# Rework of the hand-over between the two diffusion steps: last-tile bisections, feedback-part prefetch, query/key projection order, look-ahead loads and coarse search

A Trainium2 kernel in raw Bass, reviewed for correctness before it was run.

## The reference

~~~python
import numpy as np
import jax
import jax.numpy as jnp
def _softmax(x, axis=-1):
    return jax.nn.softmax(x, axis=axis)
def _gelu(x):
    return jax.nn.gelu(x, approximate=True)
def _silu(x):
    return jax.nn.silu(x)
def _sigmoid(x):
    return jax.nn.sigmoid(x)
def _layernorm(x, axis=-1, eps=1e-05):
    m = jnp.mean(x, axis=axis, keepdims=True)
    v = jnp.var(x, axis=axis, keepdims=True)
    return (x - m) / jnp.sqrt(v + eps)
def _scatter_add(tgt, idx, src, axis=0):
    return tgt.at[idx].add(src)
def _segment_sum(src, seg, n):
    return jax.ops.segment_sum(src, seg, n)
kernel_name = 'mk_adj_preln_d2_adj_r2_d8d229'
def setup_inputs(seed: int=0):
    np.random.seed(seed)
    _w = jnp.asarray
    def _rec_inputs():
        import jax
        import jax.numpy as jnp
        _gk = jax.random.key(seed)
        x = -0.0002928 + 1 * jax.random.normal(jax.random.fold_in(_gk, 1), (3327, 256), jnp.float32)
        _a = jax.random.bernoulli(jax.random.fold_in(_gk, 2), 0.00120228, (3327, 3327))
        _a = jnp.logical_or(_a, jnp.eye(3327, dtype=bool))
        _af = _a.astype(jnp.float32)
        adj = _af
        return (x, adj)
    x, adj = _rec_inputs()
    def _L0_gnn_setup():
        import jax, jax.numpy as jnp
        import numpy as np
        N = 4096
        F_IN = 256
        F_OUT = 256
        DENSITY = 0.01
        key = jax.random.key(seed)
        k_x, k_adj, k_w, k_b = jax.random.split(key, 4)
        input_features = jax.random.normal(k_x, (N, F_IN), dtype=jnp.float32)
        adj = (jax.random.uniform(k_adj, (N, N)) < DENSITY).astype(jnp.float32)
        idx = jnp.arange(N)
        adj = adj.at[idx, idx].set(1.0)
        W = jax.random.normal(k_w, (F_IN, F_OUT), dtype=jnp.float32) / np.sqrt(F_IN)
        b = jax.random.normal(k_b, (F_OUT,), dtype=jnp.float32) * 0.01
        return {'input_features': input_features, 'adj': adj, 'W': W, 'b': b}
    _L0_gnn_all = _L0_gnn_setup()
    _L0_gnn_in = {k: v for k, v in _L0_gnn_all.items() if k in ('W', 'b')}
    del _L0_gnn_all
    def _L1_gnn_setup():
        import jax, jax.numpy as jnp
        import numpy as np
        N, D_IN, D_ATTN, STEPS, P_NUC, TAU = (2048, 256, 64, 2, 0.9, 1.0)
        LN_EPS = 1e-05
        def _xavier(key, shape):
            fan_in, fan_out = (shape[-2], shape[-1])
            lim = np.sqrt(6.0 / (fan_in + fan_out))
            return jax.random.uniform(key, shape, jnp.float32, -lim, lim)
        def _adj_from_feats(Xa, W1, W2, W3):
            Q = Xa @ W1
            K = Xa @ W3
            logits = Q @ W2 @ K.T / TAU
            idx = jnp.argsort(-logits, axis=1)
            vals = jnp.take_along_axis(logits, idx, axis=1)
            csum = jnp.cumsum(jax.nn.softmax(vals, axis=1), axis=1)
            k_i = jnp.sum(csum < P_NUC, axis=1) + 1
            ranks = jnp.arange(logits.shape[1])[None, :]
            keep_sorted = ranks < k_i[:, None]
            inv = jnp.argsort(idx, axis=1)
            keep = jnp.take_along_axis(keep_sorted, inv, axis=1)
            masked = jnp.where(keep, logits, -jnp.inf)
            return jax.nn.softmax(masked, axis=1)
        key = jax.random.key(seed)
        ks = jax.random.split(key, 9)
        return {'X': jax.random.normal(ks[0], (N, D_IN), jnp.float32), 'S': jax.random.uniform(ks[1], (N, N), jnp.float32), 'W1': _xavier(ks[2], (D_IN, D_ATTN)), 'W2': _xavier(ks[3], (D_ATTN, D_ATTN)), 'W3': _xavier(ks[4], (D_IN, D_ATTN)), 'U1': _xavier(ks[5], (STEPS, D_IN, D_IN)), 'U2': _xavier(ks[6], (STEPS, D_IN, D_IN)), 'U3': _xavier(ks[7], (STEPS, D_IN, D_IN)), 'gamma': jnp.ones((D_IN,), jnp.float32), 'beta': jnp.zeros((D_IN,), jnp.float32)}
    _L1_gnn_all = _L1_gnn_setup()
    _L1_gnn_in = {k: v for k, v in _L1_gnn_all.items() if k in ('W1', 'W2', 'W3', 'U1', 'U2', 'U3', 'gamma', 'beta')}
    del _L1_gnn_all
    return {'x': x, 'adj': adj, 'L0_gnn_W': _L0_gnn_in['W'], 'L0_gnn_b': _L0_gnn_in['b'], 'L1_gnn_W1': _L1_gnn_in['W1'], 'L1_gnn_W2': _L1_gnn_in['W2'], 'L1_gnn_W3': _L1_gnn_in['W3'], 'L1_gnn_U1': _L1_gnn_in['U1'], 'L1_gnn_U2': _L1_gnn_in['U2'], 'L1_gnn_U3': _L1_gnn_in['U3'], 'L1_gnn_gamma': _L1_gnn_in['gamma'], 'L1_gnn_beta': _L1_gnn_in['beta']}
def reference(x, adj, L0_gnn_W, L0_gnn_b, L1_gnn_W1, L1_gnn_W2, L1_gnn_W3, L1_gnn_U1, L1_gnn_U2, L1_gnn_U3, L1_gnn_gamma, L1_gnn_beta):
    import jax
    import jax.numpy as jnp
    def _L0_gnn_ref(input_features, adj, W, b):
        import jax, jax.numpy as jnp
        import numpy as np
        N = 4096
        F_IN = 256
        F_OUT = 256
        DENSITY = 0.01
        A = (adj != 0).astype(input_features.dtype)
        hidden = input_features @ W + b
        deg = jnp.sum(A, axis=0)
        return A @ hidden / deg[:, None]
    def _L1_gnn_ref(X, S, W1, W2, W3, U1, U2, U3, gamma, beta):
        import jax, jax.numpy as jnp
        import numpy as np
        N, D_IN, D_ATTN, STEPS, P_NUC, TAU = (2048, 256, 64, 2, 0.9, 1.0)
        LN_EPS = 1e-05
        def _xavier(key, shape):
            fan_in, fan_out = (shape[-2], shape[-1])
            lim = np.sqrt(6.0 / (fan_in + fan_out))
            return jax.random.uniform(key, shape, jnp.float32, -lim, lim)
        def _adj_from_feats(Xa, W1, W2, W3):
            Q = Xa @ W1
            K = Xa @ W3
            logits = Q @ W2 @ K.T / TAU
            idx = jnp.argsort(-logits, axis=1)
            vals = jnp.take_along_axis(logits, idx, axis=1)
            csum = jnp.cumsum(jax.nn.softmax(vals, axis=1), axis=1)
            k_i = jnp.sum(csum < P_NUC, axis=1) + 1
            ranks = jnp.arange(logits.shape[1])[None, :]
            keep_sorted = ranks < k_i[:, None]
            inv = jnp.argsort(idx, axis=1)
            keep = jnp.take_along_axis(keep_sorted, inv, axis=1)
            masked = jnp.where(keep, logits, -jnp.inf)
            return jax.nn.softmax(masked, axis=1)
        n = X.shape[0]
        S = S + jnp.eye(n, dtype=X.dtype)
        Rf = S / jnp.clip(S.sum(axis=1, keepdims=True), 1e-12)
        Rb = S / jnp.clip(S.sum(axis=0), 1e-12)[:, None]
        Xf, Xb, Xa = (X, X, X)
        Z = jnp.zeros_like(X)
        for s in range(STEPS):
            A = _adj_from_feats(Xa, W1, W2, W3)
            Xf = Rf @ Xf
            Xb = Rb @ Xb
            Xa = A @ Xa
            Z = Z + (Xf @ U1[s] + Xb @ U2[s] + Xa @ U3[s])
        Y = X + Z
        mu = Y.mean(axis=-1, keepdims=True)
        var = Y.var(axis=-1, keepdims=True)
        return (Y - mu) / jnp.sqrt(var + LN_EPS) * gamma + beta
    h = jnp.maximum(_layernorm(x, axis=-1), 0.0)
    x = x + _L0_gnn_ref(h, adj, L0_gnn_W, L0_gnn_b)
    h = jnp.maximum(_layernorm(x, axis=-1), 0.0)
    x = x + _L1_gnn_ref(h, adj, L1_gnn_W1, L1_gnn_W2, L1_gnn_W3, L1_gnn_U1, L1_gnn_U2, L1_gnn_U3, L1_gnn_gamma, L1_gnn_beta)
    return x
_drawn_inputs = setup_inputs
def setup_inputs(seed=0):
    import zlib
    import numpy as np
    out = dict(_drawn_inputs(seed))
    spreads = {'L1_gnn_gamma': (1.0, 0.2), 'L1_gnn_beta': (0.0, 0.1)}
    factors = {'L0_gnn_b': 4.508}
    for name, (base, spread) in spreads.items():
        noise = np.random.default_rng([zlib.crc32(name.encode()), seed]).standard_normal(out[name].shape)
        drawn = base * np.exp(spread * noise) if base else spread * noise
        out[name] = jnp.asarray(drawn.astype(out[name].dtype))
    for name, factor in factors.items():
        out[name] = (out[name] * factor).astype(out[name].dtype)
    return out
~~~

## The kernel before

This version passed the check below.

Parts that the change does not touch are left out, as marked.

~~~python
import math
import numpy as np
import concourse.bass as bass
from concourse import mybir
class Idx:
    def __init__(self, g, off, base=0, unroll=2):
        self.g, self.off, self.base, self.unroll = g, off, base, unroll
        self.static = isinstance(g, int)
        self.t = unroll * g + off
        self.n = unroll * g + (off + base)
        self.slot = off % 2
        self.third = off % 3
        self.use = unroll // 2 * g + (off + base) // 2
        self.use_here = unroll // 2 * g + off // 2
    def __add__(self, d):
        return Idx(self.g, self.off + d, self.base, self.unroll)
    def inside(self, tiles):
        return not self.static or 0 <= self.t < tiles
    def ring(self, per, c):
        s = per * (self.off + self.base) + c
        return s % 2, per * (self.unroll // 2) * self.g + s // 2
def gnn_program(nc, x, adj, W, b, W1, W2, W3, U1, U2, U3, gamma, beta, out):
    f32, f16, i32 = mybir.dt.float32, mybir.dt.float16, mybir.dt.int32
    ALU, ACT, AX = mybir.AluOpType, mybir.ActivationFunctionType, mybir.AxisListType
    P = 128
    N, D = x.shape
    DA = W2.shape[0]
    KD = D // P
    T = -(-N // P)
    NP = T * P
    LAST = N - (T - 1) * P
    EPS = 1e-5
    SCALE = 1024.0
    NUCLEUS = 0.9
    CW = 512
    HT = T // 2
    HW = HT * P
    LCH = [(c, min(CW, HW - c)) for c in range(0, HW, CW)]
    TCH = [(c, min(7, T - c)) for c in range(0, T, 7)]
    HCH = [(c, min(8, T - c)) for c in range(0, T, 8)]
    NT, NH = len(TCH), len(HCH)
    TAKES = [(q, 0, 2, w) for q, (c, w) in enumerate(LCH[:-1])] + [(len(LCH) - 1, 0, 1, LCH[-1][1]), (len(LCH) - 1, 1, 1, N - HW - LCH[-1][0])]
    NL, NM = len(TAKES), 2 * len(LCH)
    RANGE = math.log(N / (1 - NUCLEUS)) + 0.01
    ROUGH = (0, 3)
    BISECTIONS = (4, 3)
    ACT_BISECTIONS = (3, 3)
    EARLY_BISECTIONS = (0, 3)
    AIM = (6.0, 16.0)
    CUT_AIM = (6.0, 24.0)
    VERIFIED = (0, 1)
    SEGMENTS = (8, 16)
    SORTED = (24, 40)
    WSUB = (N + 1) // 4
    MARGIN = 0.45
    MOVES = []
    for rough, fine in zip(ROUGH, BISECTIONS):
        half = RANGE / 2 ** (rough + 1) + (MARGIN if rough else 0.0)
        MOVES.append([RANGE / 2 ** (e + 2) for e in range(rough)] + [half / 2 ** (e + 1) for e in range(fine)])
    GMAX, RMAX = max(SEGMENTS), max(SORTED)
    KMAX = 2 + max(b + v for b, v in zip(BISECTIONS, VERIFIED)) + 1
    MOST = max(ACT_BISECTIONS)
    FIRST_BISECTIONS = (0, 0)
    LEVELS = [[r + f if r == 0 else 0] + [r + a] * (T - 1) for r, f, a in zip(ROUGH, FIRST_BISECTIONS, ACT_BISECTIONS)]
    def levels_before(q, t):
        return sum(LEVELS[v][w] for v in range(q + 1) for w in range(t % 3, T if v < q else t, 3))
    fill = {}
    FEW_ROUNDS = 4
    MORE_ROUNDS = 24
    ALL_ROUNDS = -(-N // 8)
    LOOKS = 3
    BIG = 2.0 ** 40
    TAKE = 6
    assert T == 2 * HT and NT == len(LCH) == 4
    links = {}
    adjT_d = nc.dram_tensor("adjT_d", [T, P, T * P], f16, kind="Internal").ap()
    q_d = nc.dram_tensor("q_d", [2, T, DA, P], f32, kind="Internal").ap()
    x1_d = nc.dram_tensor("x1_d", [P, T * D], f32, kind="Internal").ap()
    y_d = nc.dram_tensor("y_d", [T, P, D], f32, kind="Internal").ap()
    fb_d = nc.dram_tensor("fb_d", [T, P, 4 * D], f16, kind="Internal").ap()
    xa_d = nc.dram_tensor("xa_d", [T, P, D], f32, kind="Internal").ap()
    def sb(name, shape, dt):
        return nc.alloc_sbuf_tensor(name, shape, dt)
    sem_names = {}
    def sem(name):
        if name not in sem_names:
            sem_names[name] = nc.alloc_semaphore(name)
# ... lines 88 to 117 left out
    GROUPS = [(t, min(4, e - t)) for b, e in ((0, HT), (HT, T)) for t in range(b, e, 4)]
# ... lines 119 to 191 left out
    pairs = [nc.alloc_psum_tensor(f"banks{2 * i}", [P, 2 * CW], f32) for i in range(4)]
    bank = [pairs[i // 2][:, i % 2 * CW:(i % 2 + 1) * CW] for i in range(8)]
    pt_ps = [pairs[1], pairs[0]]
    def key_tiles(s, t, n):
        h = t // HT
        c = (s * HT + t - h * HT) * P
# ... lines 198 to 200 left out
    class Chain:
        def __init__(self, eng, name, base=0):
            self.eng, self.sem, self.base, self.count = eng, sem(name), base, 0
        def link(self, ins, hold=False):
            self.count += 1
            ins.then_inc(self.sem, 1)
            self.eng.wait_ge(self.sem, self.base + self.count)
            if hold:
                nc.vector.memset(tick[:, 0:1], 0.0)
# ... lines 210 to 212 left out
        def wait(self):
            self.eng.wait_ge(self.sem, self.base + self.count)
        def all_done(self):
            self.eng.wait_ge(self.sem, self.base + self.count)
            nc.vector.memset(tick[:, 0:1], 0.0)
    def inverse_deviation(dve, call, name, base, scale, t0, t1):
# ... lines 219 to 235 left out
    AHEAD = 6
# ... lines 237 to 273 left out
    OUT_GROUPS = [(t, 6) for t in range(0, T - 2, 6)]
# ... lines 275 to 281 left out
    DVE_SPLIT = [t for t in range(T) if t % 5 in (1, 3)]
    ACT_SPLIT = [t for t in range(T) if t not in DVE_SPLIT]
    def bc(v):
        return v.partition_broadcast(P)
    XH = T // 2
    with nc.Block() as block:
        @block.sync
        def _(sp):
# ... lines 290 to 298 left out
            sp.dma_start(w1_sb[:, :, :], W1.rearrange("(k p) n -> p k n", p=P)).then_inc(sem("w_loaded"), 16)
            sp.dma_start(wqk_sb[:, :, DA:2 * DA], W3.rearrange("(k p) n -> p k n", p=P)).then_inc(sem("w_loaded"), 16)
            sp.dma_start(w2_sb, W2).then_inc(sem("w_loaded"), 16)
            def body(i):
# ... lines 303 to 339 left out
        def _(act):
            act.wait_ge(sem("w1t_psum"), 1)
            nc.scalar.activation(w1t_sb[:, :, :].rearrange("p k c -> p (k c)"), bank[4][0:DA, 0:KD * P], ACT.Copy).then_inc(sem("w1t"), 1)
            act.wait_ge(sem("wq_psum"), 1)
            nc.scalar.activation(wqk_sb[:, :, 0:DA], bank[5][:, 0:KD * DA].rearrange("p (k c) -> p k c", c=DA), ACT.Copy).then_inc(sem("wq"), 1)
            act.wait_ge(sem("adj_pad"), 2)
            def body(i):
# ... lines 347 to 370 left out
            for q, t in enumerate(ACT_SPLIT):
# ... lines 372 to 375 left out
                act.wait_ge(sem("split_normed"), q + 1)
                nc.scalar.activation(parts[:, t, 0:D], xo_sb[q % 2][:, :], ACT.Copy).then_inc(sem("split_hi"), 1)
            adj_sweep(act, body)
        @block.vector
        def _(dve):
# ... lines 381 to 427 left out
            for q in range(0, len(DVE_SPLIT), 2):
# ... lines 429 to 435 left out
                for u, t in two:
                    nc.vector.scalar_tensor_tensor(out=parts[:, t, D:2 * D], in0=xf_sb[u][:, :], scalar=0.0, in1=parts[:, t, 0:D],
                                                   op0=ALU.max, op1=ALU.subtract).then_inc(sem("split_lo_v"), 1)
                dve.wait_ge(sem("split_lo_v"), q + len(two))
            adj_sweep(dve, body)
        @block.tensor
        def _(pe):
# ... lines 443 to 453 left out
            def body(i):
# ... lines 455 to 471 left out
                if i.inside(T):
                    if i.static and i.t == 0:
                        pe.wait_ge(sem("split_lo"), len(ACT_SPLIT))
                        pe.wait_ge(sem("split_lo_v"), len(DVE_SPLIT))
                    pe.wait_ge(sem2("at_ready")[i.slot], NH * (i.use + 1))
                    pe.wait_ge(sem2("agg_sum")[i.slot], i.use)
# ... lines 478 to 490 left out
    with nc.Block() as block:
        @block.sync
        def _(sp):
# ... lines 494 to 497 left out
            for g, (t0, n) in enumerate(GROUPS):
# ... lines 499 to 501 left out
                if g == 2:
                    sp.wait_ge(sem2("q_stored")[0], 16)
                    for m in range(2):
                        for h in range(2):
                            sp.dma_start(qs[m][h * DA:(h + 1) * DA, :], q_d[0, m]).then_inc(sem2("step_q_loaded")[m], 16)
            for u in range(2):
                sp.wait_ge(sem2("q_stored")[u], 16 * ((len(GROUPS) + 1 - u) // 2))
            sp.wait_ge(sem("x1_stored"), 16)
            sp.wait_ge(sem("u_loaded"), 48)
        @block.vector
        def _(dve):
# ... lines 513 to 523 left out
            for g, (t0, n) in enumerate(GROUPS):
                for t in range(t0, t0 + n):
                    dve.wait_ge(sem("hi_done"), t + 1)
                    nc.vector.scalar_tensor_tensor(out=parts[:, t, D:2 * D], in0=xa[:, t, :], scalar=SCALE,
                                                   in1=parts[:, t, 0:D], op0=ALU.mult, op1=ALU.subtract).then_inc(sem("lo_done"), 1)
                dve.wait_ge(sem("qk_psum"), g + 1)
                if g >= 2:
                    dve.wait_ge(sem2("q_stored")[g % 2], 16 * (g // 2))
                nc.vector.tensor_copy(q4[g % 2][:, 0:n * P], bank[4 + g % 2][0:DA, 0:n * P]).then_inc(sem("q_out"), 1)
                nc.vector.tensor_copy(key_tiles(0, t0, n), bank[4 + g % 2][DA:2 * DA, 0:n * P]).then_inc(sem("k_out"), 1)
        @block.gpsimd
        def _(pool):
# ... lines 536 to 541 left out
        def _(act):
            layernorm_sqrt(act, 1, 0, HT)
            act.wait_ge(sem("ln_ready"), 2)
            def turned(g):
                n = GROUPS[g][1] * P
                act.wait_ge(sem("XT_psum"), g + 1)
                if g >= 2:
                    act.wait_ge(sem("qk_psum"), g - 1)
                for c in range(KD):
                    nc.scalar.activation(xT[g % 2][:, c, 0:n], bank[2 * (g % 2) + c][:, 0:n], ACT.Copy).then_inc(sem("XT"), 1)
            for g, (t0, n) in enumerate(GROUPS):
                if t0 + n == HT:
# ... lines 554 to 564 left out
        def _(pe):
            def turn(g):
                t0, n = GROUPS[g]
                pe.wait_ge(sem("xa_done"), t0 + n)
                if g >= 2:
                    pe.wait_ge(sem("XT"), KD * (g - 1))
                for c in range(KD):
                    for t in range(n):
# ... lines 573 to 575 left out
            for g, (t0, n) in enumerate(GROUPS):
                if g + 1 < len(GROUPS):
                    turn(g + 1)
                pe.wait_ge(sem("XT"), KD * (g + 1))
                if g >= 2:
                    pe.wait_ge(sem("q_out"), g - 1)
                    pe.wait_ge(sem("k_out"), g - 1)
                for c in range(KD):
                    last = nc.tensor.matmul(bank[4 + g % 2][:, 0:n * P], wqk_sb[:, c, :], xT[g % 2][:, c, 0:n * P],
                                            start=(c == 0), stop=(c == KD - 1))
                last.then_inc(sem("qk_psum"), 1)
    def diffusion_step(s):
        first = s == 0
        AB, EARLY, SUB = ACT_BISECTIONS[s], EARLY_BISECTIONS[s], ROUGH[s]
        G, R = SEGMENTS[s], SORTED[s]
# ... lines 591 to 604 left out
        with nc.Block() as block:
            @block.sync
            def _(sp):
                def body(i):
                    j, k = i + 1, i + -1
                    if j.inside(T):
                        after(sp, "sx_psum", j + -1)
                        sp.dma_start(at[j.slot][:, :, :].rearrange("p t c -> p (t c)"), adjT_d[dyn(j)])\
                            .then_inc(S2("at_loaded")[j.slot], 16)
                    for ahead in ((2, 3) if i.static and i.t == -2 else (3,)):
                        m = i + ahead
                        if first and T <= m.t < T + 2:
                            after(sp, "negmax", m + -1)
                            sp.wait_ge(S("qo_stored"), 16 * 2)
                            for h in range(2):
                                sp.dma_start(qs[m.slot][h * DA:(h + 1) * DA, :], q_d[1, m.t - T]).then_inc(S2("q_loaded")[m.slot], 16)
                        if m.inside(T) and m.t >= 2:
                            after(sp, "negmax", m + -1)
                            for h in range(2):
                                sp.dma_start(qs[m.slot][h * DA:(h + 1) * DA, :], q_d[s, dyn(m)]).then_inc(S2("q_loaded")[m.slot], 16)
                    if not first and i.static and i.t == -2:
                        for n, u in enumerate((U1, U2, U3)):
                            sp.dma_start(u_sb[:, n, :, :], u[s].rearrange("(k p) n -> p k n", p=P)).then_inc(S("u_loaded"), 16)
                        for h in range(2):
                            hs = slice(h * T // 2, (h + 1) * T // 2)
                            sp.dma_start(parts_fb[:, hs, :], fb_d[hs].rearrange("t p c -> p t c")).then_inc(S("fb_loaded"), 16)
                        sp.dma_start(xa[:, :, :], xa_d.rearrange("t p d -> p t d")).then_inc(S("xa_loaded"), 16)
                    if not first and i.inside(T):
                        sp.wait_ge(S2("y_stored")[i.slot], 16 * i.use)
                        sp.dma_start(y_sb[i.slot][:, :], y_d[dyn(i)]).then_inc(S2("y_loaded")[i.slot], 16)
                    if first and k.inside(T):
                        sp.wait_ge(S2("xo")[k.slot], k.use + 1)
                        sp.dma_start(xa_d[dyn(k)], xo_sb[k.slot][:, :]).then_inc(S2("xo_stored")[k.slot], 16)
                        sp.wait_ge(S2("fb_lo")[k.slot], 2 * (k.use + 1))
                        sp.dma_start(fb_d[dyn(k)], fb_sb[:, :]).then_inc(S2("fb_stored")[k.slot], 16)
                        sp.wait_ge(S("qk_done"), k.n + 1)
                        sp.dma_start(q_d[1, dyn(k)], qo[:, :]).then_inc(S("qo_stored"), 16)
                    if k.inside(T) and (first or not k.static or k.t < T - 2):
                        sp.wait_ge(S2("y_done")[k.slot], k.use + 1)
                        sp.dma_start(y_d[dyn(k)], y_sb[k.slot][:, :]).then_inc(S2("y_stored")[k.slot], 16)
                    if not first and i.static and i.t == T - 1:
                        sp.wait_ge(S("logits_psum"), NM * 2 * T)
                        sp.dma_start(gamma_bc, bc(gamma)).then_inc(sem("scale_in"), 16)
                        sp.dma_start(beta_bc, bc(beta)).then_inc(sem("scale_in"), 16)
                        sp.wait_ge(S("sx_psum"), 2 * T)
                        sp.dma_start(x1_in.rearrange("p t d -> p (t d)"), x1_d).then_inc(sem("x1_in"), 16)
                        for u in range(2):
# ... lines 652 to 655 left out
                if first:
                    sp.wait_ge(S("qo_stored"), 16 * T)
                    for u in range(2):
                        sp.wait_ge(S2("xo_stored")[u], 16 * (T // 2))
                        sp.wait_ge(S2("fb_stored")[u], 16 * (T // 2))
                    for u in range(2):
                        sp.wait_ge(S2("y_stored")[u], 16 * (T // 2))
                else:
# ... lines 664 to 670 left out
                    for r0, r1 in ((0, even), (even, LAST)):
                        if r1 > r0:
                            sp.dma_start(out[(T - 1) * P + r0:(T - 1) * P + r1, :], yall[r0:r1, T - 1, :]).then_inc(sem("out_stored"), 16)
                    sp.wait_ge(sem("out_stored"), 16 * (len(OUT_GROUPS) + (3 if LAST % 16 and LAST > 16 else 2)))
            @block.gpsimd
            def _(pool):
# ... lines 677 to 719 left out
                def body(i):
# ... lines 721 to 734 left out
                    if first and k.inside(T):
                        pool.wait_ge(S2("xfb")[k.slot], 2 * (k.use + 1))
                        pool.wait_ge(S2("fb_stored")[1 - k.slot], 16 * (k + 1).use)
                        ch.add(nc.gpsimd.tensor_copy(fb_sb[:, 0:D], xf_sb[k.slot][:, :]))
                        ch.link(nc.gpsimd.tensor_scalar(xk_sb[:, :], xb_sb[k.slot][:, :], kappa[:, :], None, ALU.mult))
# ... lines 740 to 754 left out
            def _(act):
                act.wait_ge(S("search_consts"), 1)
                STEPS = ((), (0, 1), (), (2, 3), (), (4, 5)) if first else ((), (4, 5), (6, 7), (8, 9), (), (11,))
# ... lines 758 to 764 left out
                def sums(j, n):
# ... lines 766 to 776 left out
                    if not second:
                        if signs:
                            act.wait_ge(signs["sem"], signs["count"])
                        nc.scalar.activation(junk_a[:, 0:w], pb[u][:, 0:w], ACT.Relu, scale=sign, bias=t, accum_out=over[u][:, 0:1])\
                            .then_inc(S("relu_sum"), 1)
                    else:
                        relus.count += 1
                        relus.wait()
                        nc.scalar.activation(junk_a[:, 0:w], pb[u][:, 0:w], ACT.Sign, scale=sign, bias=t, accum_out=over[u][:, 1:2])\
                            .then_inc(S3("sums")[u], 1)
                        signs.update({"sem": S3("sums")[u], "count": before + e + 1})
                def body(i):
                    j, k, m = i + 1, i + -1, i + 2
                    def own_turned(k):
                        act.wait_ge(S("xoT_psum"), k.n + 1)
                        nc.scalar.activation(zt[:, 4:6, :].rearrange("p k c -> p (k c)"), bank[4][:, D:2 * D], ACT.Copy).then_inc(S("xoT"), 1)
                    def queries_keys(q):
                        act.wait_ge(S("z_psum"), q.n + 1)
                        act.wait_ge(S("qo_stored"), 16 * q.n)
                        nc.scalar.activation(qo[:, :], bank[7][0:DA, D:D + P], ACT.Copy)
                        nc.scalar.activation(key_tiles(1, q.t, 1), bank[7][DA:2 * DA, D:D + P], ACT.Copy)\
                            .then_inc(S("qk_done"), 1)
                    for c, (t0, n) in enumerate(TCH):
                        if k.inside(T):
                            sl, use = k.ring(NT, c)
                            act.wait_ge(S2("pt_psum")[sl], use + 1)
                            act.wait_ge(S2("pt_used")[sl], use)
                            nc.scalar.activation(pt[sl][:, 0:n * P], pt_ps[sl][:, 0:n * P], ACT.Copy).then_inc(S2("pt")[sl], 1)
                        if first and c == NT - 1 and (k + -1).inside(T):
                            queries_keys(k + -1)
                        if not first and c == 1 and (k + -1).inside(T):
                            y = k + -1
                            act.wait_ge(S("z_psum"), y.n + 1)
                            if not y.static or y.t > 0:
                                act.wait_ge(S("y_sum"), y.t)
                            nc.scalar.activation(z_sb, bank[7][:, 0:D], ACT.Copy).then_inc(S("z_copy"), 1)
                        if j.inside(T):
                            for n in STEPS[c]:
# ... lines 815 to 827 left out
                            if m.t > 0:
                                exponentials(m)
                            for n in range(0, 2):
                                sums(m, n)
                        if j.inside(T):
                            sums(j, 10)
                    if k.inside(T):
                        act.wait_ge(S("fbT_psum"), k.n + 1)
                        act.wait_ge(S("z_psum"), k.n)
                        nc.scalar.activation(zt[:, 0:4, :].rearrange("p k c -> p (k c)"), bank[7][:, :], ACT.Copy,
                                             scale=(1.0 / SCALE if first else 1.0)).then_inc(S("fbT"), 1)
                        if not first:
                            own_turned(k)
                    if j.inside(T):
                        for n in STEPS[NT + 1]:
                            sums(j, n)
                    if first and k.inside(T):
                        own_turned(k)
                    if first and i.t == T + 1:
                        exponentials(nxt)
                    if m.inside(T):
                        if first:
                            exponentials(m)
                        else:
                            for n in range(2, 4):
                                sums(m, n)
                    if i.inside(T):
                        act.wait_ge(S("sx_psum"), i.n + 1)
                        if first:
                            for n, sc in enumerate((rinv, cinv)):
# ... lines 858 to 869 left out
            def _(dve):
                K = 2 + BISECTIONS[s]
# ... lines 872 to 885 left out
                def search(i):
# ... lines 887 to 892 left out
                        dve.sem_inc(S("p_ready"), 1)
                    dve.wait_ge(S("p_ready"), i.n + 1)
                    main = ch
                    AB = ACT_BISECTIONS[s]
                    if i.static and i.t == 0:
                        AB = FIRST_BISECTIONS[s]
                    for e in range(AB, BISECTIONS[s]):
                        if e < ACT_BISECTIONS[s]:
                            ch = Chain(dve, "step_fill", base=sum(fill.values()))
                        else:
                            ch = main
                        ch.link(nc.vector.scalar_tensor_tensor(out=below[:, 0:N], in0=p, scalar=th[:, 2 + e:3 + e], in1=p,
                                                               op0=ALU.is_ge, op1=ALU.mult, accum_out=ms[:, 2 + e:3 + e]))
                        if e < BISECTIONS[s] - 1:
                            d = MOVES[s][SUB + e]
                            up, down = math.exp(d), math.exp(-d)
                            ch.link(nc.vector.tensor_scalar(factor[:, :], ms[:, 2 + e:3 + e], tg, up - down, ALU.is_ge, ALU.mult))
                            ch.link(nc.vector.scalar_tensor_tensor(out=th[:, 3 + e:4 + e], in0=factor[:, :], scalar=down,
                                                                   in1=th[:, 2 + e:3 + e], op0=ALU.add, op1=ALU.mult))
                        if e < ACT_BISECTIONS[s]:
                            fill[s, e] = ch.count
                    ch = main
                    def bracket(K):
                        t, m = th[:, 0:K], ms[:, 0:K]
                        nc.vector.tensor_scalar(least[:, 0, 0:K], m, tg, BIG, ALU.is_ge, ALU.mult)
                        nc.vector.tensor_scalar(least[:, 1, 0:K], m, tg, BIG, ALU.is_lt, ALU.mult)
                        nc.vector.scalar_tensor_tensor(out=most[:, 0, 0:K], in0=m, scalar=tg, in1=t, op0=ALU.is_ge, op1=ALU.mult)
# ... lines 920 to 1043 left out
                def add_z(k):
                    if not k.inside(T):
                        return
                    if first:
                        dve.wait_ge(S("z_psum"), k.n + 1)
                        dve.wait_ge(S("qk_done"), k.n + 1)
                        dve.wait_ge(S2("y_stored")[k.slot], 16 * k.use)
                        nc.vector.tensor_tensor(y_sb[k.slot][:, :], bank[7][:, 0:D], xa[:, k.t, :], ALU.add).then_inc(S2("y_done")[k.slot], 1)
                    else:
                        dve.wait_ge(S("y_sum"), k.t + 1)
                        nc.vector.bn_stats(stats[:, k.t, :], y_sb[k.slot][:, :]).then_inc(S2("y_done")[k.slot], 1)
                def take_logits(j, c0, c1):
                    if not j.inside(T):
                        return
# ... lines 1058 to 1067 left out
                    if c1 < NL:
                        return
                    dve.wait_ge(S("logits_free"), NL * (j.n + 1))
                    nc.vector.tensor_reduce(negmax[j.third][:, :], mine, AX.X, ALU.max, negate=True).then_inc(S("negmax"), 1)
                def a_round(ch, tg):
# ... lines 1073 to 1116 left out
                def finish(t0, t1):
# ... lines 1118 to 1123 left out
                    for h, (u0, n) in enumerate(OUT_GROUPS if t0 == 0 else [(t0, t1 - t0)]):
                        if t0 == 0:
                            dve.wait_ge(sem("y_in"), 16 * len(OUT_GROUPS))
                        for t in range(u0, u0 + n):
                            y = y_sb[t % 2][:, :] if t0 else yall[:, t, :]
# ... lines 1129 to 1132 left out
                        for t in range(u0, u0 + n):
                            nc.vector.scalar_tensor_tensor(out=yall[:, t, :], in0=yall[:, t, :], scalar=ly[:, t, :], in1=x1_in[:, t, :],
                                                           op0=ALU.mult, op1=ALU.add).then_inc(sem("out_done"), 1)
                def coarse_search(j):
                    ch = Chain(dve, "step_coarse")
                    p, t, lim = pb[j.third][:, 0:WSUB], rough_t[j.third], over[j.third][:, 5:6]
# ... lines 1139 to 1150 left out
                def body(i):
                    if i.inside(T):
                        settle(i, search(i))
                    else:
                        if first or i.t > -2:
                            take_logits(i + 2, 0, NL)
                        spread(i + -1)
                        add_z(i + -2)
                        if first and i.t == T:
                            take_logits(nxt, 0, 3)
                        if first and i.t == T + 1:
                            take_logits(nxt, 3, NL)
                            coarse_search(nxt)
                    if not first and i.static and i.t == T - 1:
                        for u in range(2):
                            dve.wait_ge(S2("y_done")[u], T - 1)
                        finish(0, T - 2)
                step_sweep(dve, body)
                if not first:
# ... lines 1170 to 1173 left out
            def _(pe):
                def logits(j, first_pair, end):
                    pe.wait_ge(S2("q_loaded")[j.slot], 32 * (j.use + 1))
                    before, k = j + -1, j + -3
                    for c, (c0, w) in list(enumerate(LCH))[first_pair:end]:
                        if c >= 2:
                            pe.wait_ge(S("logits_free"), NL * j.n + c - 1)
                        else:
                            if before.inside(T):
                                pe.wait_ge(S("logits_free"), NL * before.n + (3, NL)[c])
                            if k.inside(T):
                                sl, use = k.ring(NT, NT - 2 + c)
                                pe.wait_ge(S2("pt")[sl], use + 1)
                        for h in range(2):
                            r = slice(h * DA, (h + 1) * DA)
                            nc.tensor.matmul(pt_ps[c % 2][:, h * CW:h * CW + w], qs[j.slot][r, :], keys[r, s * HW + c0:s * HW + c0 + w],
                                             start=True, stop=True).then_inc(S("logits_psum"), 1)
                def logits_ahead(c):
                    last, (c0, w) = Idx(0, T - 1, 0, 6), LCH[c]
                    pe.wait_ge(S2("q_loaded")[nxt.slot], 32 * (nxt.use + 1))
                    pe.wait_ge(S("qk_done"), T if c == len(LCH) - 1 else T - 1)
                    pe.wait_ge(S("logits_free"), NL * T + max(0, c - 1))
                    if c < 2:
                        sl, use = last.ring(NT, NT - 2 + c)
                        pe.wait_ge(S2("pt")[sl], use + 1)
                    for h in range(2):
                        r = slice(h * DA, (h + 1) * DA)
                        nc.tensor.matmul(pt_ps[c % 2][:, h * CW:h * CW + w], qs[nxt.slot][r, :], keys[r, HW + c0:HW + c0 + w],
                                         start=True, stop=True).then_inc(S("logits_psum"), 1)
                def count_flags(i, n):
                    pe.wait_ge(S("unsettled"), LOOKS * i.n + n + 1)
                    nc.tensor.matmul(bank[0][0:1, n:n + 1], unsettled[:, :], ones8[:, 0:1], start=True, stop=True)\
                        .then_inc(S("any_psum"), 1)
                def turn_own(k):
                    pe.wait_ge(S2("xo")[k.slot], k.use + 1)
                    pe.wait_ge(S("xoT"), k.n)
                    for c in range(KD):
                        last = nc.tensor.transpose(bank[4][:, D + c * P:D + (c + 1) * P], xo_sb[k.slot][:, c * P:(c + 1) * P], ident[:, :])
                    last.then_inc(S("xoT_psum"), 1)
                def times_u(q0, q1):
                    for q in range(q0, q1):
                        last = nc.tensor.matmul(bank[7][:, 0:D], zt[:, q, :], u_sb[:, q // KD, q % KD, :], start=(q == 0), stop=(q == 5))
                    return last
                def rest_of_z(k):
                    pe.wait_ge(S("xoT"), k.n + 1)
                    last = times_u(4, 6)
                    if first:
                        for c in range(KD):
                            last = nc.tensor.matmul(bank[7][:, D:D + P], wqk_sb[:, c, :], zt[:, 4 + c, :], start=(c == 0), stop=(c == KD - 1))
                    last.then_inc(S("z_psum"), 1)
                def body(i):
                    k, m = i + -1, i + 2
                    if first and not k.inside(T) and (k + -1).inside(T):
                        rest_of_z(k + -1)
                    if k.inside(T):
                        p = pb[k.third]
                        count_flags(k, 1)
                        count_flags(k, 2)
                        pe.wait_ge(S("masked"), k.n + 1)
                        pe.wait_ge(S("search"), links[s] * (k.t + 1) + sum(links[q] for q in range(s)) * T)
                        pe.wait_ge(S("p_pad"), 3)
                        def transposes(c):
# ... lines 1236 to 1238 left out
                            if c < 2 and i.inside(T + -1):
                                pe.wait_ge(S("logits_free"), NL * (i + 1).n + (3, NL)[c])
                            for t in range(n):
                                last = nc.tensor.transpose(pt_ps[sl][:, t * P:(t + 1) * P], p[:, (t0 + t) * P:(t0 + t + 1) * P], ident[:, :])
# ... lines 1243 to 1255 left out
                        pe.wait_ge(S2("xo")[1 - k.slot], (k + 1).use)
                        for c in range(NT):
                            if c + 1 < NT:
                                transposes(c + 1)
                            if first and c == 0 and (k + -1).inside(T):
                                rest_of_z(k + -1)
                            if c >= 2 and m.inside(T):
                                logits(m, c - 2, c - 1)
                            if first and i.t == T and c >= 2:
                                logits_ahead(c - 2)
                            product(c)
                    if first and i.t == T:
                        logits_ahead(2)
                    if m.inside(T) and (first or m.t > 0):
                        logits(m, 2 if k.inside(T) else 0, len(LCH))
                    if k.inside(T):
                        pe.wait_ge(S2("xfb")[k.slot], 2 * (k.use + 1))
                        if first:
                            pe.wait_ge(S2("y_done")[1 - k.slot], (k + 1).use)
                        elif not k.static or k.t > 0:
                            pe.wait_ge(S("z_copy"), k.t)
                        if first:
                            pe.wait_ge(S("qk_done"), k.n)
                        for n, src in enumerate((xf_sb, xb_sb)):
                            for c in range(KD):
                                q = n * KD + c
                                last = nc.tensor.transpose(bank[7][:, q * P:(q + 1) * P], src[k.slot][:, c * P:(c + 1) * P], ident[:, :])
                        last.then_inc(S("fbT_psum"), 1)
                        if not first and not i.inside(T):
                            turn_own(k)
                    if i.inside(T):
                        if not first:
                            pe.wait_ge(S("fb_loaded"), 32)
                        pe.wait_ge(S2("st_ready")[i.slot], i.use + 1)
                        pe.wait_ge(S2("xfb")[1 - i.slot], 2 * (i + 1).use)
                        PARTS = 1 if first else 2
                        for n in range(PARTS):
                            if n == 1 and k.inside(T):
                                turn_own(k)
                            for t in range(T):
                                if n == 1 and t == T // 2:
                                    count_flags(i, 0)
                                mov = parts[:, t, :] if first else parts_fb[:, t, n * 2 * D:(n + 1) * 2 * D]
                                last = nc.tensor.matmul(bank[5][:, :], at[i.slot][:, t, :], mov, start=(n == 0 and t == 0),
                                                        stop=(n == PARTS - 1 and t == T - 1))
                        last.then_inc(S("sx_psum"), 1)
                        if first:
                            count_flags(i, 0)
                    if k.inside(T):
                        if first:
                            turn_own(k)
                        pe.wait_ge(S("fbT"), k.n + 1)
                        times_u(0, 4)
                        if not first:
                            rest_of_z(k)
                step_sweep(pe, body)
                if first:
                    logits_ahead(len(LCH) - 1)
    diffusion_step(0)
    diffusion_step(1)
_INS = ["x", "adj", "L0_gnn_W", "L0_gnn_b", "L1_gnn_W1", "L1_gnn_W2", "L1_gnn_W3",
        "L1_gnn_U1", "L1_gnn_U2", "L1_gnn_U3", "L1_gnn_gamma", "L1_gnn_beta"]
def kernel(**inputs):
    import numpy as _np
# ... lines 1320 to 1324 left out
    for name in _INS:
        a = _np.ascontiguousarray(inputs[name])
        arrays[f"in_{name}_dram"] = a
        args.append(nc.dram_tensor(f"in_{name}_dram", a.shape, _mybir.dt.from_np(a.dtype), kind="ExternalInput").ap())
    o = nc.dram_tensor("out_0_dram", inputs["x"].shape, _mybir.dt.float32, kind="ExternalOutput").ap()
# ... lines 1330 to 1333 left out
~~~

## The change

The change shortens the tail of the first diffusion step and the start of the second. For the last tile it computes the own-feature transpose, the keys and the final look-ahead logits before the remaining Z products, with separate semaphores for "keys written" and "queries and keys written". Most of the feedback parts are loaded for step 1 while step 0 is still finishing, and step-1 queries are fetched one tile earlier. The coarse search moves into step 1, and one ACT bisection of the last tile moves to the vector engine.

~~~diff
--- before.py
+++ after.py
@@ -61,8 +61,9 @@
     KMAX = 2 + max(b + v for b, v in zip(BISECTIONS, VERIFIED)) + 1
     MOST = max(ACT_BISECTIONS)
     FIRST_BISECTIONS = (0, 0)
     LEVELS = [[r + f if r == 0 else 0] + [r + a] * (T - 1) for r, f, a in zip(ROUGH, FIRST_BISECTIONS, ACT_BISECTIONS)]
+    LEVELS[0][T - 1] = LAST_BISECTIONS = 2
     def levels_before(q, t):
         return sum(LEVELS[v][w] for v in range(q + 1) for w in range(t % 3, T if v < q else t, 3))
     fill = {}
     FEW_ROUNDS = 4
@@ -610,9 +611,9 @@
                     if j.inside(T):
                         after(sp, "sx_psum", j + -1)
                         sp.dma_start(at[j.slot][:, :, :].rearrange("p t c -> p (t c)"), adjT_d[dyn(j)])\
                             .then_inc(S2("at_loaded")[j.slot], 16)
-                    for ahead in ((2, 3) if i.static and i.t == -2 else (3,)):
+                    for ahead in ((2, 3) if first and i.t == -2 else (3, 4) if i.t == -2 else (3,) if first else (4,)):
                         m = i + ahead
                         if first and T <= m.t < T + 2:
                             after(sp, "negmax", m + -1)
                             sp.wait_ge(S("qo_stored"), 16 * 2)
@@ -624,15 +625,19 @@
                                 sp.dma_start(qs[m.slot][h * DA:(h + 1) * DA, :], q_d[s, dyn(m)]).then_inc(S2("q_loaded")[m.slot], 16)
                     if not first and i.static and i.t == -2:
                         for n, u in enumerate((U1, U2, U3)):
                             sp.dma_start(u_sb[:, n, :, :], u[s].rearrange("(k p) n -> p k n", p=P)).then_inc(S("u_loaded"), 16)
-                        for h in range(2):
-                            hs = slice(h * T // 2, (h + 1) * T // 2)
-                            sp.dma_start(parts_fb[:, hs, :], fb_d[hs].rearrange("t p c -> p t c")).then_inc(S("fb_loaded"), 16)
+                        sp.dma_start(parts_fb[:, T - 1, :], fb_d[T - 1]).then_inc(S("fb_loaded"), 16)
                         sp.dma_start(xa[:, :, :], xa_d.rearrange("t p d -> p t d")).then_inc(S("xa_loaded"), 16)
                     if not first and i.inside(T):
                         sp.wait_ge(S2("y_stored")[i.slot], 16 * i.use)
                         sp.dma_start(y_sb[i.slot][:, :], y_d[dyn(i)]).then_inc(S2("y_loaded")[i.slot], 16)
+                    if first and i.t == T:
+                        sp.wait_ge(S("sx_psum"), T)
+                        for u in range(2):
+                            sp.wait_ge(S2("fb_stored")[u], 16 * (T // 2 - u))
+                        for hs in (slice(0, HT), slice(HT, T - 1)):
+                            sp.dma_start(parts_fb[:, hs, :], fb_d[hs].rearrange("t p c -> p t c")).then_inc(S("fb_loaded"), 16)
                     if first and k.inside(T):
                         sp.wait_ge(S2("xo")[k.slot], k.use + 1)
                         sp.dma_start(xa_d[dyn(k)], xo_sb[k.slot][:, :]).then_inc(S2("xo_stored")[k.slot], 16)
                         sp.wait_ge(S2("fb_lo")[k.slot], 2 * (k.use + 1))
@@ -790,20 +795,19 @@
                     def own_turned(k):
                         act.wait_ge(S("xoT_psum"), k.n + 1)
                         nc.scalar.activation(zt[:, 4:6, :].rearrange("p k c -> p (k c)"), bank[4][:, D:2 * D], ACT.Copy).then_inc(S("xoT"), 1)
                     def queries_keys(q):
-                        act.wait_ge(S("z_psum"), q.n + 1)
+                        act.wait_ge(S("qk_psum"), q.n + 1)
+                        nc.scalar.activation(key_tiles(1, q.t, 1), bank[7][DA:2 * DA, D:D + P], ACT.Copy).then_inc(S("k_done"), 1)
                         act.wait_ge(S("qo_stored"), 16 * q.n)
-                        nc.scalar.activation(qo[:, :], bank[7][0:DA, D:D + P], ACT.Copy)
-                        nc.scalar.activation(key_tiles(1, q.t, 1), bank[7][DA:2 * DA, D:D + P], ACT.Copy)\
-                            .then_inc(S("qk_done"), 1)
+                        nc.scalar.activation(qo[:, :], bank[7][0:DA, D:D + P], ACT.Copy).then_inc(S("qk_done"), 1)
                     for c, (t0, n) in enumerate(TCH):
                         if k.inside(T):
                             sl, use = k.ring(NT, c)
                             act.wait_ge(S2("pt_psum")[sl], use + 1)
                             act.wait_ge(S2("pt_used")[sl], use)
                             nc.scalar.activation(pt[sl][:, 0:n * P], pt_ps[sl][:, 0:n * P], ACT.Copy).then_inc(S2("pt")[sl], 1)
-                        if first and c == NT - 1 and (k + -1).inside(T):
+                        if first and c == NT - 1 and (k + -1).inside(T) and k.t < T:
                             queries_keys(k + -1)
                         if not first and c == 1 and (k + -1).inside(T):
                             y = k + -1
                             act.wait_ge(S("z_psum"), y.n + 1)
@@ -830,8 +834,10 @@
                             for n in range(0, 2):
                                 sums(m, n)
                         if j.inside(T):
                             sums(j, 10)
+                    if first and k.t == T - 1:
+                        own_turned(k)
                     if k.inside(T):
                         act.wait_ge(S("fbT_psum"), k.n + 1)
                         act.wait_ge(S("z_psum"), k.n)
                         nc.scalar.activation(zt[:, 0:4, :].rearrange("p k c -> p (k c)"), bank[7][:, :], ACT.Copy,
@@ -840,10 +846,12 @@
                             own_turned(k)
                     if j.inside(T):
                         for n in STEPS[NT + 1]:
                             sums(j, n)
-                    if first and k.inside(T):
+                    if first and k.inside(T) and k.t < T - 1:
                         own_turned(k)
+                    if first and k.t == T - 1:
+                        queries_keys(k)
                     if first and i.t == T + 1:
                         exponentials(nxt)
                     if m.inside(T):
                         if first:
@@ -895,8 +903,10 @@
                     main = ch
                     AB = ACT_BISECTIONS[s]
                     if i.static and i.t == 0:
                         AB = FIRST_BISECTIONS[s]
+                    if first and i.t == T - 1:
+                        AB = LAST_BISECTIONS
                     for e in range(AB, BISECTIONS[s]):
                         if e < ACT_BISECTIONS[s]:
                             ch = Chain(dve, "step_fill", base=sum(fill.values()))
                         else:
@@ -909,9 +919,9 @@
                             ch.link(nc.vector.tensor_scalar(factor[:, :], ms[:, 2 + e:3 + e], tg, up - down, ALU.is_ge, ALU.mult))
                             ch.link(nc.vector.scalar_tensor_tensor(out=th[:, 3 + e:4 + e], in0=factor[:, :], scalar=down,
                                                                    in1=th[:, 2 + e:3 + e], op0=ALU.add, op1=ALU.mult))
                         if e < ACT_BISECTIONS[s]:
-                            fill[s, e] = ch.count
+                            fill[s, i.t, e] = ch.count
                     ch = main
                     def bracket(K):
                         t, m = th[:, 0:K], ms[:, 0:K]
                         nc.vector.tensor_scalar(least[:, 0, 0:K], m, tg, BIG, ALU.is_ge, ALU.mult)
@@ -1153,15 +1163,16 @@
                         settle(i, search(i))
                     else:
                         if first or i.t > -2:
                             take_logits(i + 2, 0, NL)
+                        if not first and i.t == -2:
+                            coarse_search(i + 2)
                         spread(i + -1)
+                        if first and i.t == T + 1:
+                            take_logits(nxt, 3, NL)
                         add_z(i + -2)
                         if first and i.t == T:
                             take_logits(nxt, 0, 3)
-                        if first and i.t == T + 1:
-                            take_logits(nxt, 3, NL)
-                            coarse_search(nxt)
                     if not first and i.static and i.t == T - 1:
                         for u in range(2):
                             dve.wait_ge(S2("y_done")[u], T - 1)
                         finish(0, T - 2)
@@ -1190,9 +1201,9 @@
                                              start=True, stop=True).then_inc(S("logits_psum"), 1)
                 def logits_ahead(c):
                     last, (c0, w) = Idx(0, T - 1, 0, 6), LCH[c]
                     pe.wait_ge(S2("q_loaded")[nxt.slot], 32 * (nxt.use + 1))
-                    pe.wait_ge(S("qk_done"), T if c == len(LCH) - 1 else T - 1)
+                    pe.wait_ge(S("k_done"), T if c == len(LCH) - 1 else T - 1)
                     pe.wait_ge(S("logits_free"), NL * T + max(0, c - 1))
                     if c < 2:
                         sl, use = last.ring(NT, NT - 2 + c)
                         pe.wait_ge(S2("pt")[sl], use + 1)
@@ -1213,19 +1224,18 @@
                 def times_u(q0, q1):
                     for q in range(q0, q1):
                         last = nc.tensor.matmul(bank[7][:, 0:D], zt[:, q, :], u_sb[:, q // KD, q % KD, :], start=(q == 0), stop=(q == 5))
                     return last
+                def queries_keys(k):
+                    pe.wait_ge(S("xoT"), k.n + 1)
+                    for c in range(KD):
+                        last = nc.tensor.matmul(bank[7][:, D:D + P], wqk_sb[:, c, :], zt[:, 4 + c, :], start=(c == 0), stop=(c == KD - 1))
+                    last.then_inc(S("qk_psum"), 1)
                 def rest_of_z(k):
                     pe.wait_ge(S("xoT"), k.n + 1)
-                    last = times_u(4, 6)
-                    if first:
-                        for c in range(KD):
-                            last = nc.tensor.matmul(bank[7][:, D:D + P], wqk_sb[:, c, :], zt[:, 4 + c, :], start=(c == 0), stop=(c == KD - 1))
-                    last.then_inc(S("z_psum"), 1)
+                    times_u(4, 6).then_inc(S("z_psum"), 1)
                 def body(i):
                     k, m = i + -1, i + 2
-                    if first and not k.inside(T) and (k + -1).inside(T):
-                        rest_of_z(k + -1)
                     if k.inside(T):
                         p = pb[k.third]
                         count_flags(k, 1)
                         count_flags(k, 2)
@@ -1258,8 +1268,9 @@
                             if c + 1 < NT:
                                 transposes(c + 1)
                             if first and c == 0 and (k + -1).inside(T):
                                 rest_of_z(k + -1)
+                                queries_keys(k + -1)
                             if c >= 2 and m.inside(T):
                                 logits(m, c - 2, c - 1)
                             if first and i.t == T and c >= 2:
                                 logits_ahead(c - 2)
@@ -1275,8 +1286,10 @@
                         elif not k.static or k.t > 0:
                             pe.wait_ge(S("z_copy"), k.t)
                         if first:
                             pe.wait_ge(S("qk_done"), k.n)
+                        if first and k.t == T - 1:
+                            turn_own(k)
                         for n, src in enumerate((xf_sb, xb_sb)):
                             for c in range(KD):
                                 q = n * KD + c
                                 last = nc.tensor.transpose(bank[7][:, q * P:(q + 1) * P], src[k.slot][:, c * P:(c + 1) * P], ident[:, :])
@@ -1284,9 +1297,9 @@
                         if not first and not i.inside(T):
                             turn_own(k)
                     if i.inside(T):
                         if not first:
-                            pe.wait_ge(S("fb_loaded"), 32)
+                            pe.wait_ge(S("fb_loaded"), 48)
                         pe.wait_ge(S2("st_ready")[i.slot], i.use + 1)
                         pe.wait_ge(S2("xfb")[1 - i.slot], 2 * (i + 1).use)
                         PARTS = 1 if first else 2
                         for n in range(PARTS):
@@ -1301,17 +1314,21 @@
                         last.then_inc(S("sx_psum"), 1)
                         if first:
                             count_flags(i, 0)
                     if k.inside(T):
-                        if first:
+                        if first and k.t < T - 1:
                             turn_own(k)
+                        if first and k.t == T - 1:
+                            pe.wait_ge(S("fbT"), k.n + 1)
+                            queries_keys(k)
+                            logits_ahead(len(LCH) - 1)
                         pe.wait_ge(S("fbT"), k.n + 1)
                         times_u(0, 4)
+                        if first and k.t == T - 1:
+                            rest_of_z(k)
                         if not first:
                             rest_of_z(k)
                 step_sweep(pe, body)
-                if first:
-                    logits_ahead(len(LCH) - 1)
     diffusion_step(0)
     diffusion_step(1)
 _INS = ["x", "adj", "L0_gnn_W", "L0_gnn_b", "L1_gnn_W1", "L1_gnn_W2", "L1_gnn_W3",
         "L1_gnn_U1", "L1_gnn_U2", "L1_gnn_U3", "L1_gnn_gamma", "L1_gnn_beta"]
~~~

## The check

The check is the build for the chip, then a run in the instruction-level simulator with its race detector on. The run must end, and the outputs must be finite and agree with the reference within bounds. The ways it can end:

A. it passes
B. a data race: two accesses to the same memory (SBUF, PSUM or DRAM) that nothing orders, a PSUM bank conflict among them
C. a semaphore race: a wait that different increments can meet, or an increment or clear that is not ordered with a wait and can change what the wait sees
D. deadlock or hang: instructions wait on each other for ever, whether the build finds the cycle, the simulator stops, or the run times out
E. NaN or inf turns up in an output or on the way
F. wrong values: finite, but they differ from the reference by more than the check allows
G. a read of memory that was never written or still holds another tile's data, or an access out of bounds
H. the build refuses the kernel: no space, an operand or instruction that the hardware rules do not allow, or a check of the builder such as low-precision accumulation
I. the chip stops the program with an error

## The review, before the run

Sizes: N=3327, so T=26, HT=13, LAST=127, NL=5 and NM=8. D=256, DA=64. Both PE sides of the projection and Z use `bank[7]`: Z in columns 0:256, queries and keys in 256:384.

**Bank 7, last tile of step 0 (least trusted).** The new PE order at i=26, k=25 is:
- wait `fbT`>=26
- `queries_keys(k)`, which increments `qk_psum`
- `logits_ahead(3)`, which waits `k_done`>=26
- `times_u(0, 4)`
- `rest_of_z(k)`

On ACT, `queries_keys(25)` first reads `bank[7][DA:2 * DA, D:D + P]` and increments `k_done`. It then waits `qo_stored`>=400 and reads `bank[7][0:DA, D:D + P]` into `qo`, which increments `qk_done`.

PE is released by `k_done`, which comes before that second read. Nothing between there and `times_u(0, 4)` waits `qk_done`>=26:
- `fbT`>=26 was signalled earlier on ACT.
- `logits_free`>=132 comes from DVE takes.
- `q_loaded` comes from an old DMA.

So the matmuls into `bank[7][:, 0:D]`, partitions 0-127, are unordered with an ACT read of partitions 0-63 of the same bank. The columns are disjoint, but the Trainium skill's PSUM page says two engines on one bank and quadrant collide even at different addresses.

The two short logits matmuls in between may usually give ACT enough time, but that is timing, not ordering. The old code had no such pair: `rest_of_z` did Z first and the projection last, and the next writer of the bank waited `qk_done`. `add_z` still waits `qk_done` before reading the Z half, although Z itself is covered by `z_psum`. That shows the design relies on bank-level ordering.

**Bank 7, other tiles.** `z_psum` now fires before the projection matmuls. DVE `add_z` also waits `qk_done`, ACT waits `qk_psum`, and the PE transposes wait `qk_done`>=k.n and `y_done`. Safe. Accumulation groups are not broken: the projection starts either after q=5 or before q=0.

**zt and bank 4.** `own_turned(25)` overwrites `zt[:, 4:6]` before the `z_psum` wait. ACT has already passed `qk_psum`>=25, and PE issues `turn_own(25)` after the readers of tile 24. Safe.

**Keys.** `logits_ahead(0..2)` need tiles up to 24 and wait `k_done`>=25. Chunk 3 holds tile 25 and waits 26. Safe.

**Feedback parts.** At i=26 the stores issued are 13 on slot 0 and 12 on slot 1, which matches `16 * (T // 2 - u)`. `sx_psum`>=26 covers every read of `parts`. Two loads in step 0 plus one in step 1 give 48, which matches `pe.wait_ge(S("fb_loaded"), 48)`. Any further alias of `parts_fb` that is live in the tail is in lines not shown.

**Query look-ahead.** Step 1 at i=-2 tries m=1 and m=2 and loads only 2. Each later trip loads i+4 after the negmax of tile i+2. That negmax needs query i+2, fetched two trips before, so there is no cycle.

**Deadlock in the tail.** `queries_keys(24)` feeds `qk_done`=25. SP then stores `qo`, which allows the `qo` write of tile 25. DVE takes chunks 0-2 at i=26, so chunk 3 can be issued. `add_z(25)` comes after chunk 3 is taken. PE reaches `rest_of_z(25)` without needing it. Closed.

**Bisection counts.** `LEVELS[0][25]`=2 changes `levels_before` for step 1. `search` starts tile 25 at e=2 on the fill chain, and e=3 stays on the main chain, so `links` is unchanged. The key `fill[s, i.t, e]` keeps tile 0's count when tile 25 adds its own. ACT `sums` and the Pool threshold code are partly hidden. They already handle a tile with zero levels, so they probably follow `LEVELS`. A miscount there would hang or race.

**Coarse search.** `i+2` in step 1 should be the same tile as `nxt`, and ACT has issued `exponentials(nxt)` in step 0. Safe as far as shown.

**Numerics.** The same thresholds are evaluated, on another engine. No new uninitialised read is visible.

Chances: A 15%, B 66%, C 4%, D 6%, E 1%, F 3%, G 2%, H 2%, I 1%.

Forecast: B.

## The result

The version failed with a data race.

~~~text
PsumBankConflict: PSUM bank conflict (core 0): PE WRITE(banks6) and the earlier Activation READ(banks6) both use PSUM bank 7, partitions 0-31, and nothing orders them: the earlier instruction is Activation instruction #618 and engine PE is only synchronized with Activation instructions through #617. Two engines may not access one 2048-byte PSUM bank within the same 32-partition quadrant at the same time, reads included and whether or not their bytes overlap (here partitions 0-63 on Activation and 0-127 on PE): the bank is one single-ported RAM per partition and the hardware does not arbitrate. On trn2 the NEFF runs to completion and NRT reports TRAINIUM_NC_ERROR_TYPE_PSUM_COLLISION (NRT_EXEC_COMPLETED_WITH_ERR, code 1004), a colliding read can return corrupted data and a colliding Activation or DVE write is mostly dropped; measured for every pairing of a PE write, an Activation read or write and a DVE read or write in one block, clean across quadrants and across banks. Order the two with a semaphore wait, or put them on different banks. (neuron-cc's scheduler fences such pairs, in a pass concourse does not run; Tile serializes the accesses to each PSUM bank.)
Prior Instruction I-4608 : ACT Activation wait:S[step_qo_stored]>=400 out=[dt.float32@qo_set:[[128, 64], [1, 128]]] in=[dt.float32@banks6_set+768:[[1024, 64], [1, 128]], 0, 1, 0] func=ActivationFunctionType.Copy  update:S[step_qk_done]++1
Current Instruction I-15097 :  PE Matmult wait:S[step_fbT]>=26 out=[dt.float32@banks6_set+512:[[1024, 128], [1, 256]]] in=[dt.float32@u_sb_set:[[1536, 128], [1, 256]], dt.float32@zt_set:[[768, 128], [1, 128]]] start_tensor_calc=True stop_tensor_calc=False tile_size=(128, 128) tile_position=(0, 0) 
~~~

## The repair

A later version passed the same check. Against the failing version:

~~~diff
--- before.py
+++ after.py
@@ -1315,18 +1315,19 @@
                         if first:
                             count_flags(i, 0)
                     if k.inside(T):
                         if first and k.t < T - 1:
                             turn_own(k)
                         if first and k.t == T - 1:
                             pe.wait_ge(S("fbT"), k.n + 1)
                             queries_keys(k)
                             logits_ahead(len(LCH) - 1)
+                            pe.wait_ge(S("qk_done"), T)
                         pe.wait_ge(S("fbT"), k.n + 1)
                         times_u(0, 4)
                         if first and k.t == T - 1:
                             rest_of_z(k)
                         if not first:
                             rest_of_z(k)
                 step_sweep(pe, body)
     diffusion_step(0)
     diffusion_step(1)
~~~

## Why

**The fault.** On PE, the new tail for the last tile of step 0 runs in this order:

- `pe.wait_ge(S("fbT"), k.n + 1)`
- `queries_keys(k)`
- `logits_ahead(len(LCH) - 1)`
- `pe.wait_ge(S("fbT"), k.n + 1)` again
- `times_u(0, 4)`

`queries_keys(k)` writes `bank[7][:, D:D + P]`, and `times_u(0, 4)` writes `bank[7][:, 0:D]`.

ACT reads the projection twice, and both reads have to fall between those two PE writes. The change put the key copy first, ending in `.then_inc(S("k_done"), 1)`. Next comes `act.wait_ge(S("qo_stored"), 16 * q.n)`, and then the copy of `bank[7][0:DA, D:D + P]` into `qo`, ending in `.then_inc(S("qk_done"), 1)`.

PE learns of the first read only. `logits_ahead(3)` waits `k_done`>=26, because `T` is 26 and chunk 3 is the last. The second `fbT`>=26 wait is already met, since ACT raises `fbT` before its `queries_keys(k)`. No PE wait before `times_u(0, 4)` asks for `qk_done`>=26.

**The message, matched.**
- The prior instruction waits `S[step_qo_stored]>=400`, which is 16 * 25, so `q.n` is 25. It writes `qo` and raises `step_qk_done`.
- Its input offset 768 in `banks6` is 512 + 256, which is column `D` of bank 7.
- The current instruction waits `S[step_fbT]>=26`, writes offset 512 with 256 columns and has `start_tensor_calc=True`. It is the q=0 matmul of `times_u(0, 4)` for k=25, at i=26.
- PE is synchronized with ACT through #617 and the read is #618. The key copy directly precedes the `qo` copy on ACT, so #617 fits the key copy, although the message does not name it.

The byte ranges are disjoint (columns 256 to 383 against 0 to 255). The partitions overlap (0-63 against 0-127), and the rule applies per bank and quadrant.

**Why earlier tiles are clean.** For them, PE's next writes to bank 7 after the projection are the transposes of `xf_sb` and `xb_sb`. `pe.wait_ge(S("qk_done"), k.n)` stands before those, and it covers both ACT copies of the previous tile. Only the last tile has its own projection and its own `times_u(0, 4)` in the same trip.

The version before had a single increment, on the second of the two copies. Its `logits_ahead` waited that same `qk_done`, and the last tile's projection followed all its Z products.

**The repair.** One line is added: `pe.wait_ge(S("qk_done"), T)`, after `logits_ahead` and before `times_u(0, 4)`. The 26th increment comes from tile 25's `qo` copy, so the read has completed before PE writes the bank. This is a real ordering and cures the fault; it does not merely silence the check. Its place after the look-ahead keeps the early release of the last logits through `k_done`.

The wait cannot close a cycle. Beyond `qk_psum`>=26, which PE has already raised, the `qo` copy waits for `qo_stored`>=400, which means the stores of tiles 0 to 24. SP issues those by its trip i=25, and they need `qk_done` only up to 25.

**What has nothing to do with it.** The later version passed with this line alone added. So the new `LAST_BISECTIONS`, the `fill` key, the `parts_fb` loads and the 48 count, the query look-ahead and the moved coarse search did not fail this check.

**Not settled.** The message shows a missing order. It does not show that the two accesses overlapped in time. The cost of the extra wait is not shown either.

## On a chip

It can do harm: the Trainium skill's PSUM page reports that a TensorE write and a ScalarE read on one bank and quadrant, even at disjoint columns, raise a collision error (status 1004) when they overlap in time, and that colliding reads mostly return wrong data. By the code, the damaged data would be `qo` for the last tile, which is stored to `q_d[1]` and used as step-1 queries. Whether the two accesses overlap in time on a chip is not run; two logits matmuls and a DMA wait stand between the release and the accesses.

## The review in hindsight

The review was right in the letter and in the place. The deciding step was to list, for bank 7 at i=26, each PE write and ACT read in engine order, and then to ask which wait releases PE: "PE is released by `k_done`, which comes before that second read."

It then closed the other candidates one by one: `fbT` is raised earlier on ACT, `logits_free`>=132 comes from DVE, and `q_loaded` from an old DMA. It also did not let the disjoint columns settle the matter, because the rule is per bank and quadrant. The tool's two instructions are the pair it named.

Its separate check of the other tiles, where the transposes wait `qk_done`>=k.n, correctly confined the fault to the last tile. The later pass also agrees with the places it called safe.

## What to carry to other kernels

When one completion semaphore is split so that a consumer can start earlier, list, in the new program order, every later writer of the memory whose reads the old signal covered, and check which of the two new signals it waits on. In PSUM make that list per bank and quadrant, since disjoint columns do not make a read and a write by two engines safe. Look at first and last trips on their own: a reordered tail can put two accesses side by side that a wait separates in every other trip.
